# A change to a kernel

A Trainium2 kernel in raw Bass. Each change is traced through the code before it is run; then its result is given, and at the end why.

## The inputs

The reference program's inputs, by name, type and shape:

~~~text
L0_attn_x: float32 [4, 1024, 1024]
L0_attn_wq_w: float32 [1024, 1024]
L0_attn_wq_b: float32 [1024]
L0_attn_wk_w: float32 [1024, 256]
L0_attn_wk_b: float32 [256]
L0_attn_wv_w: float32 [1024, 256]
L0_attn_wv_b: float32 [256]
L0_attn_wo_w: float32 [1024, 1024]
L0_attn_wo_b: float32 [1024]
L0_ffn_router_w: float32 [4, 1024]
L0_ffn_A: float32 [4, 16, 1024]
L0_ffn_B: float32 [4, 1024, 16]
L0_c: float32 [4, 1024]
L0_wmod: float32 [1024, 6144]
~~~

## The kernel

This version passes the check below. Parts that the changes do not touch are left out, as marked.

~~~python
from contextlib import ExitStack
from dataclasses import dataclass
from typing import Any
import concourse.bass as bass
from concourse import mybir
ALU = mybir.AluOpType
ACT = mybir.ActivationFunctionType
F32 = mybir.dt.float32
F32R = mybir.dt.float32r
BF16 = mybir.dt.bfloat16
AX_X = mybir.AxisListType.X
P = 128
EPS = 1e-5
GATE_FLOOR = 0.25
def is_int(i, value):
    return isinstance(i, int) and i == value
@dataclass
class Ahead:
# ... lines 19 to 38 stand in the diff
    S = NTOK // NB
    KT = D // P
    NKV = w_k.shape[1]
    HD = 32
    REP = D // NKV
    G = NKV // HD
    E = 4
# ... lines 46 to 49 left out
    assert S == 2 * BLK and REP * HD == P and KT == 8 and NBLK == 8 and G == 8
    NIT = NB * G
    q_hi_d = nc.dram_tensor("q_hi_d", (NIT, P, S), F32, kind="Internal").ap()
    q_lo_d = nc.dram_tensor("q_lo_d", (NIT, P, S), F32, kind="Internal").ap()
    k_hi_d = nc.dram_tensor("k_hi_d", (NIT * HD, S), F32, kind="Internal").ap()
    k_lo_d = nc.dram_tensor("k_lo_d", (NIT * HD, S), F32, kind="Internal").ap()
    v_d = nc.dram_tensor("v_d", (NIT, P, S // P, HD), F32, kind="Internal").ap()
    att_d = nc.dram_tensor("att_d", (NIT, P, S), F32, kind="Internal").ap()
    mod_raw_d = nc.dram_tensor("mod_raw_d", (4, NB, D), F32, kind="Internal").ap()
    mod_gate_d = nc.dram_tensor("mod_gate_d", (4, NB, D), F32, kind="Internal").ap()
    with ExitStack() as whole:
        def keep(name, shape, dt):
            return whole.enter_context(nc.sbuf_tensor(name, shape, dt))
        def sem(name):
            return whole.enter_context(nc.semaphore(name))
        ident = keep("ident", [P, P], F32)
        q_at = -(-nc.sbuf_base // 32) * 32
        q_st = keep("q_st", [3 * HD + 2, 4, 2, S], F32R)
        k_at = q_at + 8 * S * 4
# ... lines 69 to 81 stand in the diff
                q_hi_d, q_lo_d, k_hi_d, k_lo_d, v_d, mod_raw_d, mod_gate_d, ahead, q_at, k_at, m_at)
        wo_hi = keep("wo_hi", [P, KT, D], F32R)
        wo_at = nc.sbuf_base
        wo_lo = keep("wo_lo", [P, KT, D], F32R)
        assert nc.sbuf_base == wo_at + KT * D * 4
        wo_f = nc.alloc_sbuf_tensor_at("wo_f", [P, KT, D], F32, offset=wo_at)
        attend(nc, w_o, ident, wo_hi, wo_lo, wo_f, q_hi_d, q_lo_d, k_hi_d, k_lo_d, v_d, att_d, ahead, two_sum)
        finish(nc, x, b_o, lora_in, lora_out, earlier_in, ident, wo_hi, wo_lo, att_d, mod_raw_d, mod_gate_d, out,
               s_ps, q_at, k_at)
def project(nc, x, w_q, w_k, w_v, b_q, b_k, b_v, c_t, w_mod, ident_in, ident,
            q_hi_d, q_lo_d, k_hi_d, k_lo_d, v_d, mod_raw_d, mod_gate_d, ahead, q_at, k_at, m_at):
    NTOK, D = x.shape
    NB = c_t.shape[2]
    KT = D // P
    NKV = w_k.shape[1]
    KVT = NKV // P
    HD = 32
    G = NKV // HD
# ... lines 100 to 103 left out
    QG, KG, VG = KT, KVT, BLK // P
# ... lines 105 to 116 left out
    MODULATE = {-1: [("rows", 0)], 3: [("mod", 0), ("rows", 1)], 11: [("mod", 1)]}
# ... lines 118 to 171 left out
    with ExitStack() as ctx:
        def sb(name, shape, dt):
            return ctx.enter_context(nc.sbuf_tensor(name, shape, dt))
        def sem(name):
            return ctx.enter_context(nc.semaphore(name))
# ... lines 177 to 206 left out
        m_ps = ahead.s_ps[:, 1, 0:512]
# ... lines 208 to 241 left out
        with nc.Block() as block:
            @block.sync
            def _(sp):
# ... lines 245 to 250 left out
                sp.dma_start(ident[:, :], ident_in).then_inc(small_in, 16)
# ... lines 252 to 254 left out
                def load(item):
# ... lines 256 to 270 left out
                    else:
                        ch = item[1]
                        rows = slice((ch % KT) * P, (ch % KT + 1) * P)
                        if ch < KT:
                            sp.dma_start(stage[:, slot, :], w_q[rows, :]).then_inc(stage_in[slot], 16)
                        else:
                            sp.dma_start(stage[:, slot, 0:NKV], w_k[rows, :]).then_inc(stage_in[slot], 16)
                            sp.dma_start(stage[:, slot, NKV:2 * NKV], w_v[rows, :]).then_inc(stage_in[slot], 16)
# ... lines 279 to 285 left out
                def do(i, b, par, evs, vec):
                    cols = slice(par * BLK, (par + 1) * BLK)
                    for ev in evs:
                        if ev == ("fetch", 0) and is_int(i, 0):
                            pass
                        elif ev[0] == "w":
                            if ev[1] + SLOTS < W_CHUNKS:
                                load(("w", ev[1] + SLOTS))
                        elif ev[0] == "fetch":
                            fetch(i * 2 + (2 + ev[1]))
                        elif ev[0] == "group" and ev[1] < QK:
                            g = ev[1]
                            if g < QG:
                                dst_hi = q_hi_d.rearrange("i p s -> (i p) s")
                                dst_lo = q_lo_d.rearrange("i p s -> (i p) s")
                                rows = bass.ds(b * (G * P) + g * P, P)
                            else:
                                dst_hi, dst_lo = k_hi_d, k_lo_d
                                rows = bass.ds(b * (G * HD) + (g - QG) * P, P)
                            sp.wait_ge(o_hi_done, i * QK + (g + 1))
                            sp.dma_start(dst_hi[rows, cols], o_hi[:, g % 2, :].bitcast(F32)).then_inc(qk_out[g % 2], 16)
                            sp.wait_ge(o_lo_done, i * QK + (g + 1))
                            sp.dma_start(dst_lo[rows, cols], o_lo[:, g % 2, :].bitcast(F32)).then_inc(qk_out[g % 2], 16)
                        elif ev[0] == "group":
# ... lines 310 to 312 left out
                            sp.dma_start(dst, v_f[:, v % 2, :].rearrange("p (i c) -> p i c", c=HD))\
                              .then_inc(v_out[v % 2], 16)
                        elif ev[0] == "pairs":
# ... lines 316 to 318 left out
                            for row, src in ((0, k_hi_d), (1, k_hi_d), (2, k_lo_d)):
                                sp.dma_start(ahead.k_st[row * HD:(row + 1) * HD, 0, :].bitcast(F32), src[0:HD, :])\
                                  .then_inc(ahead.k_in[0], 16)
                            for pair in range(3):
                                for row, src in ((0, q_hi_d), (1, q_lo_d), (2, q_hi_d)):
                                    sp.dma_start(ahead.q_st[row * HD:(row + 1) * HD, pair, :, :].bitcast(F32),
# ... lines 325 to 335 stand in the diff
                            sp.wait_ge(stage_used, vec * (2 * SLOTS) + (MOD_CHUNKS + ev[1] * SLOTS))
                            for s in range(SLOTS):
                                sp.dma_start(stage[:, s, :],
                                             w_mod_t[:, ev[1] * SLOTS + s, bass.ds(vec * D + 2 * D, D)])\
                                  .then_inc(stage_in[s], 16)
                        elif ev == ("mod", 1):
# ... lines 342 to 351 left out
            def _(act):
                act.wait_ge(small_in, 80)
                nc.scalar.activation(ce[:, :, :], cs[:, :, :], ACT.Exp, scale=-1.0).then_inc(c_exp, 1)
# ... lines 355 to 360 left out
                def do(i, b, par, evs, vec):
                    for ev in evs:
                        if ev[0] == "stats":
                            half = i * 2 + (2 + ev[1])
                            act.wait_ge(stats_done, half + 1)
                            nc.scalar.activation(std[:, :], mv[:, :, 1], ACT.Sqrt, bias=eps[:, 0:1])\
                              .then_inc(std_done, 1)
# ... lines 368 to 375 stand in the diff
                            hf, kt = ev[1:]
                            tile = tile_at(i, hf, kt)
                            if kt == 0 and hf == 0 and not is_int(i, -1):
# ... lines 379 to 382 left out
                        elif ev[0] == "group" and ev[1] < QK:
# ... lines 384 to 390 left out
            def _(pool):
                def weights(ch):
                    slot, kt = slot_of(("w", ch)), ch % KT
                    pool.wait_ge(w_hi_done, ch + 1)
                    nc.gpsimd.tensor_tensor(w_lo[:, kt, D:NW], stage[:, slot, 0:NW - D],
                                            w_hi[:, kt, D:NW].bitcast(F32),
                                            ALU.subtract).then_inc(wkv_lo_done, 1)
                def do(i, b, par, evs, vec):
                    for ev in evs:
                        if ev[0] == "turn":
# ... lines 401 to 404 left out
                            nc.gpsimd.tensor_tensor(h_lo[1 - par][:, kt, cols], h_f[:, bank_at(i, hf, kt), :],
                                                    h_hi[1 - par][:, kt, cols].bitcast(F32), ALU.subtract)\
                              .then_inc(h_lo_done, 1)
                        elif ev[0] == "w" and ev[1] >= KT:
                            weights(ev[1])
                        elif ev[0] == "group" and ev[1] < QK:
                            g = ev[1]
                            pool.wait_ge(o_hi_done, i * QK + (g + 1))
                            nc.gpsimd.tensor_tensor(o_lo[:, g % 2, :], o_f[:, g % 2, :],
                                                    o_hi[:, g % 2, :].bitcast(F32), ALU.subtract)\
# ... lines 415 to 418 left out
            def _(dve):
# ... lines 420 to 425 left out
                nc.vector.tensor_tensor(cr[:, :, :], cs[:, :, :], ce[:, :, :], ALU.mult).then_inc(c_step, 1)
# ... lines 427 to 429 left out
                def do(i, b, par, evs, vec):
                    for ev in evs:
# ... lines 432 to 470 left out
                        elif ev[0] == "w" and ev[1] < KT:
                            ch = ev[1]
                            dve.wait_ge(w_hi_done, ch + 1)
                            nc.vector.tensor_tensor(w_lo[:, ch, 0:D], stage[:, slot_of(ev), :],
                                                    w_hi[:, ch, 0:D].bitcast(F32), ALU.subtract)\
                              .then_inc(wq_lo_done, 1)
                        elif ev[0] == "turn":
# ... lines 478 to 484 left out
                            nc.vector.tensor_scalar(h_f[:, bank, :], t_ps[:, bank, 0:HALF],
                                                    scale1[:, kt, bass.ds(at, 1)], shift[:, kt, bass.ds(at, 1)],
                                                    ALU.mult, ALU.add).then_inc(h_ready, 1)
                        elif ev[0] == "group":
# ... lines 489 to 501 left out
                        elif ev[0] == "scores":
                            e = ev[1]
                            if e == 0:
                                nc.vector.memset(ahead.k_st[3 * HD:3 * HD + 2, :, :].bitcast(F32), 1.0)
                            dve.wait_ge(ahead.s_ready, e + 1)
                            nc.vector.tensor_reduce(ahead.mx[:, e // 16, e % 16:e % 16 + 1], ahead.s_ps[:, e % 2, :],
# ... lines 508 to 516 stand in the diff
                            nc.vector.tensor_copy(mrow[:, :], m_ps[:, 0:HALF]).then_inc(row_step, 1)
                            dve.wait_ge(row_step, vec * 3 + 1)
                            nc.vector.tensor_scalar(mmax[:, :], mrow[:, :], GATE_FLOOR, None, ALU.max)
# ... lines 520 to 522 left out
                            nc.vector.scalar_tensor_tensor(mmax[:, :], mrow[:, :], 0.0, mmax[:, :], ALU.is_ge, ALU.mult)
                            nc.vector.scalar_tensor_tensor(mmin[:, :], mrow[:, :], 0.0, mmin[:, :], ALU.is_lt, ALU.mult)\
# ... lines 525 to 530 left out
            def _(pe):
                pe.wait_ge(c_done, 1)
                def modulate(c, kt):
# ... lines 534 to 536 left out
                    for j in range(4):
                        last = nc.tensor.matmul((m_ps, m1_ps)[c][32 * j:32 * j + 32, 0:HALF], c_rep[:, kt, :],
# ... lines 539 to 541 left out
                def first_groups(kt):
                    pe.wait_ge(h_lo_done, 2 * kt + 2)
                    pe.wait_ge(wq_lo_done, kt + 1)
                    for g in range(OBANKS):
                        for n, (h, w) in enumerate(((h_hi, w_hi), (h_hi, w_lo), (h_lo, w_hi))):
# ... lines 547 to 550 left out
                def do(i, b, par, evs, vec):
                    for ev in evs:
                        if ev[0] == "turn":
# ... lines 554 to 559 left out
                            for t in range(HT):
                                last = nc.tensor.transpose(t_ps[:, bank_at(i, hf, kt), t * P:(t + 1) * P],
                                                           normed(i, hf)[:, t, kt * P:(kt + 1) * P], ident[:, :])
                            last.then_inc(turned, 1)
                        elif ev == ("modulate", 0):
                            for kt in range(KT):
                                modulate(0, kt)
                        elif ev[0] == "modulate":
                            modulate(1, ev[2])
                        elif ev[0] == "shift":
                            c = ev[1]
                            pe.wait_ge(mod_step, 3 * c + 1)
                            for part in range(2):
                                last = nc.tensor.transpose((m_ps, m1_ps)[c][:, (2 + part) * P:(3 + part) * P],
                                                           o_f[:, 0, (2 * c + part) * P:(2 * c + part + 1) * P],
                                                           ident[:, :])
                            last.then_inc(mod_step, 1)
                        elif ev[0] == "first":
                            first_groups(ev[1])
                        elif ev[0] == "scores":
                            e = ev[1]
                            pair, jj, t = e // 16, e // KT % 2, e % KT
                            if e == 0:
                                pe.wait_ge(row_ready, NB)
                                pe.wait_ge(ahead.k_in[0], 48)
                            if e % 16 == 0:
# ... lines 586 to 603 stand in the diff
                            g = ev[1]
                            if g == 0:
                                pe.wait_ge(h_lo_done, i * (2 * KT) + 2 * KT)
# ... lines 607 to 610 left out
                            for kt in range(KT):
                                for n, (h, w) in enumerate(((h_hi, w_hi), (h_hi, w_lo), (h_lo, w_hi))):
# ... lines 613 to 622 left out
                        elif ev[0] == "mod":
                            part = ev[1]
                            if part == 0 and not (is_int(vec, 0)):
                                pe.wait_ge(row_ready, vec)
                            for s in range(SLOTS):
                                pe.wait_ge(stage_in[s], vec * 32 + (stage_base[s] + 16 * (part + 1)))
                                for j in range(4):
                                    last = nc.tensor.matmul(m_ps[32 * j:32 * j + 32, 0:HALF],
                                                            c_rep[:, part * SLOTS + s, :],
                                                            stage[:, s, j * HALF:(j + 1) * HALF],
                                                            start=(part == 0 and s == 0),
                                                            stop=(part == 1 and s == SLOTS - 1))
# ... lines 635 to 638 left out
def attend(nc, w_o, ident, wo_hi, wo_lo, wo_f, q_hi_d, q_lo_d, k_hi_d, k_lo_d, v_d, att_d, ahead, two_sum):
    NIT, _, S = q_hi_d.shape
    HD = 32
    REP = P // HD
    KT = w_o.shape[0] // P
    D = w_o.shape[1]
    SCALE = float(HD) ** -0.5
    QW = 512
    NQW = S // QW
    HEADS = REP // NQW
    NPAIR = NIT * REP // HEADS
    NKT = S // P
    STEPS = NKT
    TILES = STEPS * REP
    STACK = 3 * HD
    ROWS = STACK + 2
    QR = 4
    NS = HEADS * NKT
    ADDED = (0, 1, 2, 5, 6, 7)
    SUMS = len(ADDED) - 1
    LATE = (6, 7)
    TWO = 3
    TWO_STEPS = (5, 6, 7)
# ... lines 662 to 668 stand in the diff
    START_STEPS = [3, 3, 2, 2, 2, 2, 2, 2]
    assert sum(START_STEPS) == len(START_PLAN)
    STEADY_PLAN = [(1, e) for e in range(NS // 2, NS)] + [(2, e) for e in range(NS // 2)]
    def below(i, value):
        return isinstance(i, int) and i < value
    def beside(pair, slot, s):
        if is_int(pair, 0):
            at = sum(START_STEPS[:s])
            part = START_PLAN[at:at + START_STEPS[s]]
        else:
            part = STEADY_PLAN[2 * s:2 * s + 2]
        return [(pair + by, (slot + by) % QR, e) for by, e in part
                if not isinstance(pair, int) or pair + by < NPAIR]
    with ExitStack() as ctx:
        def sb(name, shape, dt):
            return ctx.enter_context(nc.sbuf_tensor(name, shape, dt))
        def ps(name, shape):
# ... lines 686 to 692 stand in the diff
        ones = sb("ones", [P, HD], F32)
        num_sb = sb("num_sb", [P, 2, QW], F32)
        den_t = sb("den_t", [P, QW // 32, 32], F32)
        rden_c = sb("rden_c", [P, QW // 32], F32)
        rden = sb("rden", [P, QW], F32)
        a_sb = sb("a_sb", [P, 2, QW], F32)
# ... lines 699 to 705 stand in the diff
        wo_in = [sem(f"wo_in{k}") for k in range(2)]
        wo_hi_done = sem("wo_hi_done")
        consts = sem("consts")
# ... lines 709 to 718 left out
        den_taken = sem("den_taken")
# ... lines 720 to 722 left out
        def pairs(eng, do):
            for pair in range(QR):
                do(pair, pair, pair // 2)
            with eng.Fori(1, NPAIR // QR - 1) as n:
                for slot in range(QR):
                    do(n * QR + slot, slot, n * 2 + slot // 2)
            for pair in range(NPAIR - QR, NPAIR):
                do(pair, pair % QR, pair // 2)
        with nc.Block() as block:
            @block.sync
            def _(sp):
                def load_q(pair, slot):
                    for row, src in ((0, q_hi_d), (1, q_lo_d), (2, q_hi_d)):
                        sp.dma_start(q_st[row * HD:(row + 1) * HD, slot, :, :].bitcast(F32),
                                     src.rearrange("i (j d) s -> (i j) d s", d=HD)[bass.ds(pair * HEADS, HEADS)]
                                     .rearrange("j d s -> d j s")).then_inc(q_in[slot], 16)
                def load_k(it, u):
                    for row, src in ((0, k_hi_d), (1, k_hi_d), (2, k_lo_d)):
                        sp.dma_start(k_st[row * HD:(row + 1) * HD, u, :].bitcast(F32), src[bass.ds(it * HD, HD), :])\
                          .then_inc(k_in[u], 16)
                def load_v(it, u):
# ... lines 744 to 754 stand in the diff
                        sp.dma_start(att_d.rearrange("i p s -> (i p) s")[bass.ds(pair * (HEADS * HD), HEADS * HD),
                                                                         h * QW:(h + 1) * QW],
                                     a_sb[h * HEADS * HD:(h + 1) * HEADS * HD, par, :]).then_inc(a_out[par], 16)
# ... lines 758 to 761 left out
                def do(pair, slot, it):
                    u = slot // 2
                    if is_int(pair, 1):
                        for part in range(2):
                            ks = slice(part * KT // 2, (part + 1) * KT // 2)
                            sp.dma_start(wo_f[:, ks, :], w_o.rearrange("(k p) n -> p k n", p=P)[:, ks])\
                              .then_inc(wo_in[part], 16)
                    if not below(pair, 1):
# ... lines 770 to 772 left out
                    if below(pair, NPAIR - QR + 1) or not isinstance(pair, int):
                        load_q(pair + (QR - 1), (slot + QR - 1) % QR)
                    if slot % 2 == 1 and not is_int(it, NIT - 1):
                        if not below(pair, 2):
                            sp.wait_ge(num_done, (pair - 1) * STEPS)
                        load_v(it + 1, 1 - u)
                    if not below(pair, 2):
                        store(pair - 2, slot % 2)
                    if not is_int(pair, NPAIR - 1):
                        put_max(pair + 1, (slot + 1) % QR)
                pairs(sp, do)
                store(NPAIR - 2, NPAIR % 2)
                store(NPAIR - 1, (NPAIR - 1) % 2)
                for u in range(2):
                    sp.wait_ge(a_out[u], 16 * NQW * NPAIR // 2)
            @block.gpsimd
            def _(pool):
                nc.gpsimd.memset(ones[:, :], 1.0).then_inc(consts, 1)
                def join(pair, par):
                    pool.wait_ge(sum_done, pair * SUMS + SUMS)
                    pool.wait_ge(two_done, pair * REP + REP)
# ... lines 794 to 797 left out
                def do(pair, slot, it):
                    if not below(pair, 1):
                        join(pair - 1, (slot - 1) % 2)
                    total = p_sum[:, slot % 2, :, :]
                    for n, kt in enumerate(ADDED[1:]):
                        if is_int(pair, NPAIR - 1) and kt in LATE:
                            continue
                        pool.wait_ge(exp_done, pair * TILES + (kt * REP + REP))
                        if n == 0:
                            if not below(pair, 2):
# ... lines 808 to 813 left out
                        if kt == DIVIDE_AFTER and not below(pair, 2):
                            divide(pair - 2, slot % 2)
                def divide(pair, par):
                    pool.wait_ge(rden_step, pair * 2 + 2)
                    pool.wait_ge(num_taken, pair + 1)
                    if not below(pair, 2):
                        pool.wait_ge(a_out[par], (pair - par) * (8 * NQW))
                    nc.gpsimd.tensor_tensor(a_sb[:, par, :], rden[:, :], num_sb[:, par, :], ALU.mult).then_inc(a_ready, 1)
                pairs(pool, do)
                divide(NPAIR - 2, NPAIR % 2)
                divide(NPAIR - 1, (NPAIR - 1) % 2)
            @block.scalar
            def _(act):
# ... lines 827 to 837 stand in the diff
                        act.wait_ge(a_ready, pair - 1)
                    nc.scalar.copy(num_sb[:, par, :], num_ps[:, :]).then_inc(num_taken, 1)
                def do(pair, slot, it):
                    for s in range(STEPS):
                        if not below(pair, 1):
# ... lines 843 to 845 left out
                            else:
                                act.wait_ge(two_done, (pair - 1) * REP + REP)
                        if isinstance(pair, int) and s in SPLIT_AT.get(pair, {}):
                            split(SPLIT_AT[pair][s])
                        for c in range(REP):
                            act.wait_ge(st_ready, pair * TILES + (s * REP + c + 1))
                            nc.scalar.activation(p_t[:, s, c, :], st_ps[:, c % 2, :], ACT.Exp, scale=SCALE)\
# ... lines 853 to 860 stand in the diff
            def _(dve):
                def maximum(pair, slot, e):
                    if e == 0 and not below(pair, 2):
                        dve.wait_ge(m_turned, pair - 1)
# ... lines 865 to 876 stand in the diff
                        dve.wait_ge(joined, pair * 16)
                    nc.vector.tensor_reduce(two_sum[:, c, :], p_t[:, TWO:TWO + 2, c, :].rearrange("p s q -> p q s"),
                                            AX_X, ALU.add).then_inc(two_done, 1)
                def divide(pair, piece):
                    if piece == 0:
                        dve.wait_ge(sum_used, pair + 1)
                        if is_int(pair, NPAIR - 1):
                            dve.wait_ge(two_used, 1)
                        nc.vector.transpose(den_t[:, :, :].rearrange("p c r -> p (c r)"), den_ps[:, :])\
                          .then_inc(den_taken, 1)
                    elif piece == 1:
                        dve.wait_ge(den_taken, pair + 1)
                        nc.vector.reciprocal(rden_c[:, :], den_t[:, :, 0]).then_inc(rden_step, 1)
                    else:
                        dve.wait_ge(rden_step, pair * 2 + 1)
                        if not below(pair, 1):
# ... lines 893 to 895 left out
                def split(k):
                    dve.wait_ge(wo_hi_done, k + 1)
# ... lines 898 to 909 stand in the diff
                            maximum(*item)
                        if is_int(pair, NPAIR - 1):
                            split(s)
                pairs(dve, do)
                add_two(NPAIR - 1, REP - 1)
                for pair in (NPAIR - 2, NPAIR - 1):
# ... lines 916 to 918 left out
            def _(pe):
                pe.wait_ge(consts, 1)
                def entry(pair, slot, e, n):
                    if e == 0 and n == 0:
                        pe.wait_ge(q_in[slot], (pair - slot) * (48 // QR) + 48)
                        if slot % 2 == 0:
                            pe.wait_ge(k_in[slot // 2], (pair - slot) * (48 // QR) + 48)
                    if n == 0 and not (is_int(pair, 0) and e < 2):
                        pe.wait_ge(max_done, pair * NS + (e - 1))
                    jj, t = e // NKT, e % NKT
                    part = nc.tensor.matmul(s_ps[:, e % 2, n * QW:(n + 1) * QW],
                                            q_st[0:STACK, slot, jj, t * P:(t + 1) * P],
                                            k_st[0:STACK, slot // 2, n * QW:(n + 1) * QW],
# ... lines 932 to 951 stand in the diff
                def add_num(pair, slot, s):
                    pe.wait_ge(exp_done, pair * TILES + (s * REP + REP))
                    if s == 0:
                        if slot % 2 == 0:
                            pe.wait_ge(v_in[slot // 2], (pair - slot) * (16 // QR) + 16)
                        if not below(pair, 1):
                            pe.wait_ge(num_taken, pair)
                    for c in range(REP):
                        last = nc.tensor.matmul(num_ps[c * HD:(c + 1) * HD, :], v_sb[:, slot // 2, s, :],
                                                p_t[:, s, c, :], start=s == 0, stop=s == NKT - 1)
                    last.then_inc(num_done, 1)
                def add_sum(pair, par):
                    last = is_int(pair, NPAIR - 1)
                    if last:
                        pe.wait_ge(sum_done, pair * SUMS + SUMS - len(LATE))
# ... lines 967 to 976 stand in the diff
                    done.then_inc(sum_used, 1)
                def add_two(pair):
                    pe.wait_ge(two_done, pair * REP + REP)
                    for c in range(REP):
                        nc.tensor.matmul(den_ps[c * HD:(c + 1) * HD, :], ones[:, :], two_sum[:, c, :],
                                         start=False, stop=False)
                    for kt in LATE:
                        for c in range(REP):
                            done = nc.tensor.matmul(den_ps[c * HD:(c + 1) * HD, :], ones[:, :], p_t[:, kt, c, :],
                                                    start=False, stop=kt == LATE[-1])
                    done.then_inc(two_used, 1)
                def after(pair, slot, s):
                    return (pair, slot, s + 1) if s < STEPS - 1 else (pair + 1, (slot + 1) % QR, 0)
                def do(pair, slot, it):
                    for s in range(STEPS):
                        before = (pair, slot, s - 1) if s else (pair - 1, (slot - 1) % QR, STEPS - 1)
                        if not (below(pair, 1) and s == 0):
# ... lines 994 to 1001 stand in the diff
                        coming = after(pair, slot, s)
                        last = is_int(pair, NPAIR - 1) and s == STEPS - 1
# ... lines 1004 to 1016 left out
                add_num(NPAIR - 1, QR - 1, STEPS - 1)
                add_sum(NPAIR - 1, (NPAIR - 1) % 2)
                add_two(NPAIR - 1)
def finish(nc, x, b_o, lora_in, lora_out, earlier_in, ident, wo_hi, wo_lo, att_d, mod_raw_d, mod_gate_d, out,
           s_ps, q_at, k_at):
    NTOK, D = x.shape
    KT = D // P
    NB = mod_raw_d.shape[1]
    G = att_d.shape[0] // NB
    E = 4
# ... lines 1027 to 1033 left out
    with ExitStack() as ctx:
        def sb(name, shape, dt):
            return ctx.enter_context(nc.sbuf_tensor(name, shape, dt))
        def at(name, shape, dt, offset):
            return nc.alloc_sbuf_tensor_at(name, shape, dt, offset=offset)
        def ps(name, shape):
            return ctx.enter_context(nc.psum_tensor(name, shape, F32))
        def sem(name):
            return ctx.enter_context(nc.semaphore(name))
# ... lines 1043 to 1134 left out
        with nc.Block() as block:
# ... lines 1136 to 1184 left out
            def _(pool):
                def do(slot, b, t):
                    now = tile_of(slot, b, t, 0)
                    if now:
# ... lines 1189 to 1191 left out
                        nc.gpsimd.tensor_tensor(a_lo[:, u, :, :], a_f[:, u, :, :], a_hi[:, u, :, :].bitcast(F32),
                                                ALU.subtract).then_inc(a_lo_done, 1)
# ... lines 1194 to 1200 left out
                    if isinstance(slot, int) and 2 <= slot < 2 + NB:
# ... lines 1202 to 1207 left out
                        nc.gpsimd.tensor_tensor(up_lo[0:ER, bb, :], up_f[0:ER, :], up_hi[0:ER, bb, :].bitcast(F32),
                                                ALU.subtract).then_inc(up_step, 1)
# ... lines 1210 to 1212 left out
            def _(act):
                def do(slot, b, t):
# ... lines 1215 to 1231 left out
                    if now:
# ... lines 1233 to 1235 left out
                        for kt in range(KT):
                            last = nc.scalar.activation(h_t[:, tt % 2, kt, :], t_ps[:, kt * P:(kt + 1) * P],
                                                        ACT.Identity, bias=batch(shift2, bb)[:, kt:kt + 1],
                                                        scale=batch(scale2, bb)[:, kt:kt + 1])
# ... lines 1240 to 1251 left out
            def _(dve):
# ... lines 1253 to 1259 left out
                def do(slot, b, t):
                    now = tile_of(slot, b, t, 2)
                    if now:
# ... lines 1263 to 1269 left out
                        nc.vector.tensor_tensor(xs, xs, batch(ga, bb), ALU.mult).then_inc(ln_step, 1)
# ... lines 1271 to 1298 left out
                    if mids:
# ... lines 1300 to 1311 left out
                        rows = logit.unsqueeze(2).broadcast_to([P, E, E])
# ... lines 1313 to 1316 left out
                        nc.vector.tensor_scalar(low[:, :], logit, top[:, 0:1], None, ALU.subtract).then_inc(low_ready, 1)
# ... lines 1318 to 1459 left out
~~~

## The check

Each version is built for the chip and then run in the instruction-level simulator with its race detector on. The run must end, and the outputs must be finite and agree with the reference within bounds. A version can fail by a data race, a semaphore race, a deadlock, NaN or inf, wrong values, a read of memory that it has not written, or a refusal by the build. The simulator fills memory that was never written with NaN and refuses most reads of bytes that still belong to an earlier tile.

## Change 1, to the kernel above

~~~diff
--- before.py
+++ after.py
@@ -19,20 +19,26 @@
     q_st: Any
     k_st: Any
     mx: Any
-    m_hi: Any
-    m_lo: Any
+    m_parts: Any
+    m_t: Any
+    m_rows: Any
     s_ps: Any
     q_in: Any
     k_in: Any
     s_ready: Any
     max_done: Any
     m_turned: Any
+    m_ready: Any
     m_hi_done: Any
     m_lo_done: Any
     m_in: Any
     qk_out: Any
     v_out: Any
 AHEAD = 22
+def put_row(sp, q_st, slot, m_rows, landed):
+    rows = q_st[96:98, slot, :, :].bitcast(F32).rearrange("h j (t b r) -> h b (j t) r", b=4, r=32)
+    for b in range(4):
+        sp.dma_start(rows[:, b, :, :], m_rows[32 * b:32 * b + 32, :].bitcast(F32)).then_inc(landed, 16)
 def adaln_block(nc, x, w_q, w_k, w_v, w_o, b_q, b_k, b_v, b_o, lora_in, lora_out, c_t, w_mod, ident_in, earlier_in, out):
     NTOK, D = x.shape
     NB = c_t.shape[2]
@@ -69,13 +75,15 @@
         k_st = keep("k_st", [3 * HD + 2, 2, S], F32R)
         two_sum = keep("two_sum", [P, 4, 512], F32)
         m_at = k_at + 2 * S * 4 + 4 * 512 * 4
-        m_hi = keep("m_hi", [16, P], F32R)
-        m_lo = keep("m_lo", [16, P], F32R)
-        assert nc.sbuf_base == m_at + 2 * P * 4
+        m_parts = keep("m_parts", [P, 32], F32R)
+        m_t = keep("m_t", [P, 32], F32)
+        m_rows = keep("m_rows", [P, 32], F32R)
         mx = keep("mx", [P, 2, 16], F32)
+        keep("c_room", [P, 128], F32)
+        assert nc.sbuf_base == m_at + 8 * 32 * 4
         s_ps = whole.enter_context(nc.psum_tensor("s_ps", [P, 2, S], F32))
-        ahead = Ahead(q_st, k_st, mx, m_hi, m_lo, s_ps, [sem(f"q_in{u}") for u in range(4)],
-                      [sem(f"k_in{u}") for u in range(2)], sem("s_ready"), sem("max_done"), sem("m_turned"),
+        ahead = Ahead(q_st, k_st, mx, m_parts, m_t, m_rows, s_ps, [sem(f"q_in{u}") for u in range(4)],
+                      [sem(f"k_in{u}") for u in range(2)], sem("s_ready"), sem("max_done"), sem("m_turned"), sem("m_ready"),
                       sem("m_hi_done"), sem("m_lo_done"), sem("m_in"),
                       [sem(f"qk_out{s}") for s in range(2)], [sem(f"v_out{s}") for s in range(2)])
         project(nc, x, w_q, w_k, w_v, b_q, b_k, b_v, c_t, w_mod, ident_in, ident,
@@ -325,11 +333,8 @@
                                                  src.rearrange("i (j d) s -> (i j) d s", d=HD)[2 * pair:2 * pair + 2]
                                                  .rearrange("j d s -> d j s")).then_inc(ahead.q_in[pair], 16)
                         elif ev[0] == "negate":
-                            sp.wait_ge(ahead.m_lo_done, 1)
-                            for n, part in enumerate((ahead.m_hi, ahead.m_lo)):
-                                sp.dma_start(ahead.q_st[3 * HD + n:3 * HD + n + 1, 0, :, :].bitcast(F32)
-                                             .rearrange("o j s -> o (j s)"), part[:, :].bitcast(F32))\
-                                  .then_inc(ahead.m_in, 16)
+                            sp.wait_ge(ahead.m_ready, 1)
+                            put_row(sp, ahead.q_st, 0, ahead.m_rows, ahead.m_in)
                         elif ev[0] == "rows":
                             if ev == ("rows", 0) and is_int(vec, 0):
                                 sp.wait_ge(wkv_lo_done, KT)
@@ -368,8 +373,8 @@
                         elif ev[0] == "w":
                             weights(ev[1])
                         elif ev[0] == "negate":
-                            act.wait_ge(ahead.m_turned, 1)
-                            nc.scalar.activation(ahead.m_hi[:, :], ahead.s_ps[0:16, 0, 0:P], ACT.Copy, scale=-1.0)\
+                            act.wait_ge(ahead.max_done, 16)
+                            nc.scalar.activation(ahead.m_parts[:, 0:16], ahead.mx[:, 0, :], ACT.Copy, scale=-1.0)\
                               .then_inc(ahead.m_hi_done, 1)
                             nc.scalar.activation(std[:, 0:1], eps[:, 0:1], ACT.Exp)
                         elif ev[0] == "turn":
@@ -508,9 +513,14 @@
                                                     AX_X, ALU.max).then_inc(ahead.max_done, 1)
                         elif ev[0] == "negate":
                             dve.wait_ge(ahead.m_hi_done, 1)
-                            nc.vector.scalar_tensor_tensor(ahead.m_lo[:, :], ahead.s_ps[0:16, 0, 0:P], -1.0,
-                                                           ahead.m_hi[:, :].bitcast(F32), ALU.mult, ALU.subtract)\
-                              .then_inc(ahead.m_lo_done, 1)
+                            nc.vector.scalar_tensor_tensor(ahead.m_parts[:, 16:32], ahead.mx[:, 0, :], -1.0,
+                                                           ahead.m_parts[:, 0:16].bitcast(F32), ALU.mult,
+                                                           ALU.subtract).then_inc(ahead.m_lo_done, 1)
+                            dve.wait_ge(ahead.m_lo_done, 1)
+                            nc.vector.transpose(ahead.m_t[:, :], ahead.m_parts[:, :].bitcast(F32))\
+                              .then_inc(ahead.m_turned, 1)
+                            dve.wait_ge(ahead.m_turned, 1)
+                            nc.vector.tensor_copy(ahead.m_rows[:, :], ahead.m_t[:, :]).then_inc(ahead.m_ready, 1)
                         elif ev == ("mod", 1):
                             dve.wait_ge(stage_used, vec * (2 * SLOTS) + (MOD_CHUNKS + 2 * SLOTS))
                             dve.wait_ge(row_out, vec * (16 * 8))
@@ -586,18 +596,12 @@
                                 pe.wait_ge(ahead.q_in[pair], 48)
                             if e >= 2:
                                 pe.wait_ge(ahead.max_done, e - 1)
-                            if e == AHEAD - 2:
-                                pe.wait_ge(ahead.m_lo_done, 1)
                             for n in range(2):
                                 last = nc.tensor.matmul(ahead.s_ps[:, e % 2, n * BLK:(n + 1) * BLK],
                                                         ahead.q_st[0:3 * HD, pair, jj, t * P:(t + 1) * P],
                                                         ahead.k_st[0:3 * HD, 0, n * BLK:(n + 1) * BLK],
                                                         start=True, stop=True)
                             last.then_inc(ahead.s_ready, 1)
-                        elif ev[0] == "negate":
-                            pe.wait_ge(ahead.max_done, AHEAD - 3)
-                            nc.tensor.matmul(ahead.s_ps[0:16, 0, 0:P], ahead.mx[:, 0, :], ident[:, :],
-                                             start=True, stop=True).then_inc(ahead.m_turned, 1)
                         elif ev[0] == "group" and is_int(i, 0) and ev[1] < OBANKS:
                             pass
                         elif ev[0] == "group":
@@ -662,7 +666,7 @@
     SUM_STEP = 7
     DIVIDE_STEPS = (1, 2, 3)
     DIVIDE_AFTER = 2
-    TURN_STEP = 5
+    NEGATE_STEP = 4
     SPLIT_AT = {1: {2: 0, 4: 1, 6: 2}, 2: {2: 3, 4: 4, 6: 5}, 3: {2: 6, 4: 7}}
     assert KT == NKT and NS == 16 and sorted(ADDED + (TWO, TWO + 1)) == list(range(NKT))
     START_PLAN = [(1, e) for e in range(AHEAD - NS, NS)] + [(2, e) for e in range(NS // 2)]
@@ -686,7 +690,8 @@
             return ctx.enter_context(nc.psum_tensor(name, shape, F32))
         def sem(name):
             return ctx.enter_context(nc.semaphore(name))
-        q_st, k_st, mx, m_hi, m_lo, s_ps = ahead.q_st, ahead.k_st, ahead.mx, ahead.m_hi, ahead.m_lo, ahead.s_ps
+        q_st, k_st, mx, s_ps = ahead.q_st, ahead.k_st, ahead.mx, ahead.s_ps
+        m_parts, m_t, m_rows, m_ready = ahead.m_parts, ahead.m_t, ahead.m_rows, ahead.m_ready
         v_sb = sb("v_sb", [P, 2, NKT, HD], F32)
         p_t = sb("p_t", [P, NKT, REP, QW], F32)
         p_sum = sb("p_sum", [P, 2, REP, QW], F32)
@@ -699,7 +704,6 @@
         st_ps = ps("st_ps", [P, 2, QW])
         num_ps = ps("num_ps", [P, QW])
         den_ps = ps("den_ps", [P, QW])
-        m_ps = den_ps[0:NS, 0:P]
         q_in, k_in, s_ready, max_done = ahead.q_in, ahead.k_in, ahead.s_ready, ahead.max_done
         m_turned, m_hi_done, m_lo_done, m_in = ahead.m_turned, ahead.m_hi_done, ahead.m_lo_done, ahead.m_in
         v_in = [sem(f"v_in{u}") for u in range(2)]
@@ -744,11 +748,8 @@
                     sp.dma_start(v_sb[:, u, :, :], v_d.rearrange("i p t c -> (i p) t c")[bass.ds(it * P, P)])\
                       .then_inc(v_in[u], 16)
                 def put_max(pair, slot):
-                    sp.wait_ge(m_lo_done, pair + 1)
-                    for n, part in enumerate((m_hi, m_lo)):
-                        sp.dma_start(q_st[STACK + n:STACK + n + 1, slot, :, :].bitcast(F32)
-                                     .rearrange("o j s -> o (j s)"), part[:, :].bitcast(F32))\
-                          .then_inc(m_in, 16)
+                    sp.wait_ge(m_ready, pair + 1)
+                    put_row(sp, q_st, slot, m_rows, m_in)
                 def store(pair, par):
                     sp.wait_ge(a_ready, pair + 1)
                     for h in range(NQW):
@@ -827,11 +828,11 @@
                 def split(k):
                     act.wait_ge(wo_in[k // (KT // 2)], 16)
                     nc.scalar.copy(wo_hi[:, k, :], wo_f[:, k, :]).then_inc(wo_hi_done, 1)
-                def max_hi(pair):
-                    act.wait_ge(m_turned, pair + 1)
-                    if not is_int(pair, 0):
-                        act.wait_ge(m_in, pair * 32)
-                    nc.scalar.activation(m_hi[:, :], m_ps, ACT.Copy, scale=-1.0).then_inc(m_hi_done, 1)
+                def max_hi(pair, slot):
+                    act.wait_ge(max_done, pair * NS + NS)
+                    act.wait_ge(m_turned, pair)
+                    nc.scalar.activation(m_parts[:, 0:NS], mx[:, slot % 2, :], ACT.Copy, scale=-1.0)\
+                      .then_inc(m_hi_done, 1)
                 def take_num(pair, par):
                     act.wait_ge(num_done, pair * STEPS + STEPS)
                     if not below(pair, 2):
@@ -853,8 +854,8 @@
                               .then_inc(exp_done, 1)
                             if c == 1 and s == 0 and not below(pair, 1):
                                 take_num(pair - 1, (slot - 1) % 2)
-                            if c == 1 and s == TURN_STEP and not is_int(pair, NPAIR - 1):
-                                max_hi(pair + 1)
+                            if c == REP - 1 and s == NEGATE_STEP and not is_int(pair, NPAIR - 1):
+                                max_hi(pair + 1, (slot + 1) % QR)
                 pairs(act, do)
                 take_num(NPAIR - 1, (NPAIR - 1) % 2)
             @block.vector
@@ -865,12 +866,17 @@
                     dve.wait_ge(s_ready, pair * NS + (e + 1))
                     nc.vector.tensor_reduce(mx[:, slot % 2, e:e + 1], s_ps[:, e % 2, :], AX_X, ALU.max)\
                       .then_inc(max_done, 1)
-                def max_lo(pair):
+                def max_lo(pair, slot):
                     dve.wait_ge(m_hi_done, pair + 1)
-                    if not is_int(pair, 0):
-                        dve.wait_ge(m_in, pair * 32)
-                    nc.vector.scalar_tensor_tensor(m_lo[:, :], m_ps, -1.0, m_hi[:, :].bitcast(F32), ALU.mult,
-                                                   ALU.subtract).then_inc(m_lo_done, 1)
+                    nc.vector.scalar_tensor_tensor(m_parts[:, NS:2 * NS], mx[:, slot % 2, :], -1.0,
+                                                   m_parts[:, 0:NS].bitcast(F32), ALU.mult, ALU.subtract)\
+                      .then_inc(m_lo_done, 1)
+                def turn_max(pair):
+                    dve.wait_ge(m_lo_done, pair + 1)
+                    nc.vector.transpose(m_t[:, :], m_parts[:, :].bitcast(F32)).then_inc(m_turned, 1)
+                    dve.wait_ge(m_turned, pair + 1)
+                    dve.wait_ge(m_in, pair * 64)
+                    nc.vector.tensor_copy(m_rows[:, :], m_t[:, :]).then_inc(m_ready, 1)
                 def add_two(pair, c):
                     dve.wait_ge(exp_done, pair * TILES + ((TWO + 1) * REP + c + 1))
                     if c == 0 and not below(pair, 1):
@@ -898,12 +904,14 @@
                     nc.vector.tensor_tensor(wo_lo[:, k, :], wo_f[:, k, :], wo_hi[:, k, :].bitcast(F32), ALU.subtract)
                 def do(pair, slot, it):
                     for s in range(STEPS):
-                        if s == TURN_STEP + 1 and not is_int(pair, NPAIR - 1):
-                            max_lo(pair + 1)
+                        if s == NEGATE_STEP + 1 and not is_int(pair, NPAIR - 1):
+                            max_lo(pair + 1, (slot + 1) % QR)
                         if s == 0 and not below(pair, 1):
                             add_two(pair - 1, REP - 1)
                         if s in TWO_STEPS:
                             add_two(pair, TWO_STEPS.index(s))
+                        if s == NEGATE_STEP + 1 and not is_int(pair, NPAIR - 1):
+                            turn_max(pair + 1)
                         if s in DIVIDE_STEPS and not below(pair, 2):
                             divide(pair - 2, DIVIDE_STEPS.index(s))
                         for item in beside(pair, slot, s):
@@ -932,20 +940,12 @@
                                             start=True, stop=True)
                     if n == NQW - 1:
                         part.then_inc(s_ready, 1)
-                def turn_max(pair, slot):
-                    pe.wait_ge(max_done, pair * NS + NS)
-                    if is_int(pair, 1):
-                        pe.wait_ge(m_lo_done, 1)
-                    elif not below(pair, 3):
-                        pe.wait_ge(den_taken, pair - 2)
-                    nc.tensor.matmul(m_ps, mx[:, slot % 2, :], ident[:, :], start=True, stop=True)\
-                      .then_inc(m_turned, 1)
                 def scores(pair, slot, s, c):
                     h, jj = c // HEADS, c % HEADS
                     if not (below(pair, 1) and s == 0 and c < 2):
                         pe.wait_ge(exp_done, pair * TILES + (s * REP + c - 1))
                     if s == 0 and c == 0:
-                        pe.wait_ge(m_in, pair * 32 + 32)
+                        pe.wait_ge(m_in, pair * 64 + 64)
                     nc.tensor.matmul(st_ps[:, c % 2, :], k_st[:, slot // 2, s * P:(s + 1) * P],
                                      q_st[:, slot, jj, h * QW:(h + 1) * QW], start=True, stop=True)\
                       .then_inc(st_ready, 1)
@@ -967,10 +967,8 @@
                         pe.wait_ge(den_taken, NPAIR - 1)
                     else:
                         pe.wait_ge(joined, pair * 16 + 16)
-                        if is_int(pair, NPAIR - 2):
-                            pe.wait_ge(den_taken, NPAIR - 2)
-                        else:
-                            pe.wait_ge(m_lo_done, pair + 3)
+                        if not below(pair, 1):
+                            pe.wait_ge(den_taken, pair)
                     for c in range(REP):
                         done = nc.tensor.matmul(den_ps[c * HD:(c + 1) * HD, :], ones[:, :], p_sum[:, par, c, :],
                                                 start=True, stop=not last)
@@ -994,8 +992,6 @@
                             add_num(*before)
                         if s == SUM_STEP and not below(pair, 1):
                             add_sum(pair - 1, (slot - 1) % 2)
-                        if s == TURN_STEP and not is_int(pair, NPAIR - 1):
-                            turn_max(pair + 1, (slot + 1) % QR)
                         scores(pair, slot, s, 2)
                         scores(pair, slot, s, 3)
                         halves = [(item, n) for item in beside(pair, slot, s) for n in range(NQW)]
~~~

### Trace

1. Hunks in order.
- `Ahead`: `m_hi`/`m_lo` give way to `m_parts`, `m_t`, `m_rows`, with a new semaphore `m_ready`. `put_row` is new: four DMAs into `q_st[96:98, slot]`.
- Allocation: three [128,32] tensors, then `mx`, then `c_room`; a new size assert.
- Project: SP, ACT and DVE `negate` rewritten, PE `negate` removed, along with the `m_lo_done` wait at `e == AHEAD - 2`.
- Attend constants and names: `NEGATE_STEP = 4`, `m_ps` over `den_ps` gone.
- Attend SP: `put_max` waits `m_ready`.
- Attend ACT: `max_hi` reads `mx` at step 4.
- Attend DVE: `max_lo`, then new `turn_max`, at step 5.
- Attend PE: `turn_max` gone, `m_in` counted by 64, `add_sum` waits `den_taken`.

2. Allocation. Per partition: `m_parts` 128 B, `m_t` 128, `m_rows` 128, `mx` 2*16*4 = 128, `c_room` 512. The sum is 1024 = 8*32*4, so the assert holds. The old total was 1024 + 128, so later tensors move down by 128 B and no space is added.

3. Does something in `project` share these bytes? `m_at` is passed there and its use is left out. The old assert bounded that region at 1024 B, and `c_room` suggests the setup for `c`. `mx` now lies inside it, and its first write is the reduce of score 0. Suppose the tenant is `c_rep`, read by PE in `modulate` and `mod`. PE runs `pe.wait_ge(row_ready, NB)` before score 0, and the `mod` event of vector v waits only for `row_ready` at v, so all vectors are complete by then. DVE writes `mx` after `dve.wait_ge(ahead.s_ready, e + 1)`, which a later PE matmul raises. Those readers precede the write. The placement itself stays unseen, as do the extents `finish` builds from `q_at` and `k_at`.

4. What does the transpose produce? The Trainium skill states that VectorE transposes 32x32 blocks independently. For [128,32] there are four blocks: `m_t[32b+c, r] = m_parts[32b+r, c]`. The printed `divide` relies on the same layout: it transposes `den_ps` and takes `den_t[:, :, 0]`. Column c is h*16+e, with h = 0 for hi and 1 for lo, and e = jj*8+t.

5. Does `put_row` put these where the matmul reads? The destination splits s into t (8), b (4), r (32), and `(j t)` merges because 8*128 = 1024 equals the j step. For b = 1 the source is partitions 32..63, in order c then r. The destination order is h (2), jt (16), r (32). Element c = 17, r = 5 goes to partition 97, j 0, t 1, s = 128+32+5 = 165. It came from query partition 37 of score e = 1, which is `t * P + 37` = 165. Both sides hold 1024 elements. The shapes [2,16,32] and [32,32] differ, but the old copy also paired [1,2048] with [16,128]. Each side takes its partitions from dim 0, as the access rule for DMA needs.

6. Operand legality. ACT Copy goes SBUF to SBUF with F32R output. `scalar_tensor_tensor` reads `mx` and `m_parts[:, 0:16]`, both starting at partition 0, so no quadrant difference arises, and its output columns 16:32 are disjoint from its input. The transpose has 4-byte types on both sides. `tensor_copy` writes F32R values that are already rounded, so hi and lo survive. All 32 columns of `m_parts` are written before the transpose, so no NaN enters.

7. Project order. DVE reduces scores 0..19 and then meets `negate`; the exact list is left out, but the old PE waits (`max_done` at 19, `m_lo_done` before score 20) place it there. ACT waits `max_done` 16, which is exactly all of `mx[:, 0, :]`; scores 16 onward write `mx[:, 1, :]`. On DVE, lo waits `m_hi_done` 1, transpose waits `m_lo_done` 1, copy waits `m_turned` 1. The Trainium skill warns that a same-engine read after write needs a wait, and each has one. SP waits `m_ready` 1. Score 20 no longer shares `s_ps[:, 0, :]` with a transposed maximum and still waits `max_done` 19, whose count covers score 18's read. The removed PE wait guarded nothing else printed.

8. Attend, pair 0. The start plan has 10 items of pair 1 (e = 6..15) over steps 0..3 (3+3+2+2), so `max_done` reaches 32 by step 3. `max_hi(1, 1)` at step 4 waits 1*16+16 = 32 and `m_turned` 1, the latter protecting `m_parts`. `max_lo(1)` waits `m_hi_done` 2. `turn_max(1)` waits `m_lo_done` 2, then `m_turned` 2, then `m_in` 64, and raises `m_ready` to 2. `put_max(1)` waits 2, and pair 1's scores wait `m_in` 128. All counts agree.

9. Middle pair p = 10. Steps 0..3 finish pair 11's e 8..15, giving `max_done` 192 = 11*16+16. Step 4 starts pair 12 in `mx[:, 0]`, last used for pair 10; `maximum` waits `m_turned` 11, raised by pair 10's transpose during pair 9, after both readers of that `mx`. Pair 11's `mx[:, 1]` is untouched until pair 13, whose `m_turned` 12 wait covers it.

10. Can `m_t` or `m_rows` be overwritten early? Copy p raised `m_ready` to p+1, its four DMAs brought `m_in` to 64(p+1), PE scores of p waited for that, ACT's exponentials followed, then `max_hi(p+1)` and `m_hi_done`. Hence DVE's next transpose comes after the old copy, and `dve.wait_ge(m_in, pair * 64)` protects `m_rows` itself. Four DMAs share one semaphore, but the wait takes the whole 64 and no fifth can be in flight.

11. Is there a cycle? ACT at step 4 waits for DVE's step 3 reductions, which need PE's step 3 entries; those entries wait on `max_done` two scores back. DVE at step 5 waits for ACT after tile (4,3), whose scores PE issues before the step 4 entries. PE's step 5 entries need DVE's step 4 work only. Every edge points backward.

12. `den_ps`. It is now only the denominator bank. `add_sum(p)` runs at step 7 of pair p+1 and waits `den_taken` p, raised by `divide(p-1, 0)` at step 1 of that pair on DVE. For p = 0 the bank has no earlier reader inside this block. The last pair keeps its `den_taken, NPAIR - 1` wait. No bank conflict is printed.

13. Last trip: pair NPAIR-1 skips negate on ACT and DVE and `put_max` on SP together, so the totals match. With NIT = 8*NB the parity of slots holds, and the loop body uses Python integers for `slot`.

14. Weighing: no fault was found. The riskiest new access is `mx` laid inside the region at `m_at`; for PE readers it is closed by `pe.wait_ge(row_ready, NB)` followed by `s_ready`. The remaining doubts are left-out placements and the builder's treatment of the `put_row` shapes. The forecast is a pass.

Verdict before the run: it passes the check (chance of passing: 81 in 100).

### Result

The version passed the check. It also gave the right result on a Trainium2 chip.

## Why change 1 passed

A near version read memory that it had not written, or went out of bounds:

~~~text
RuntimeError: Attempt to read data for sbuf tensor q_st (id: 7) accessed memory that's potentially conflicting with
  - q_f_49 (line 73, 
~~~

From that version to this one (the hunks that bear on the fault; 7 others are left out):

~~~diff
--- before.py
+++ after.py
@@ -35,8 +36,8 @@
     v_out: Any
 AHEAD = 22
-def put_row(sp, q_f, slot, m_t, landed):
-    rows = q_f[96:98, slot, :, :].rearrange("h j (t b r) -> h b (j t) r", b=4, r=32)
+def put_row(sp, q_st, slot, m_rows, landed):
+    rows = q_st[96:98, slot, :, :].bitcast(F32).rearrange("h j (t b r) -> h b (j t) r", b=4, r=32)
     for b in range(4):
-        sp.dma_start(rows[:, b, :, :], m_t[32 * b:32 * b + 32, :]).then_inc(landed, 16)
+        sp.dma_start(rows[:, b, :, :], m_rows[32 * b:32 * b + 32, :].bitcast(F32)).then_inc(landed, 16)
 def adaln_block(nc, x, w_q, w_k, w_v, w_o, b_q, b_k, b_v, b_o, lora_in, lora_out, c_t, w_mod, ident_in, earlier_in, out):
     NTOK, D = x.shape
@@ -71,5 +72,4 @@
         q_at = -(-nc.sbuf_base // 32) * 32
         q_st = keep("q_st", [3 * HD + 2, 4, 2, S], F32R)
-        q_f = nc.alloc_sbuf_tensor_at("q_f", [3 * HD + 2, 4, 2, S], F32, offset=q_at)
         k_at = q_at + 8 * S * 4
         k_st = keep("k_st", [3 * HD + 2, 2, S], F32R)
@@ -333,6 +334,6 @@
                                                  .rearrange("j d s -> d j s")).then_inc(ahead.q_in[pair], 16)
                         elif ev[0] == "negate":
-                            sp.wait_ge(ahead.m_turned, 1)
-                            put_row(sp, ahead.q_f, 0, ahead.m_t, ahead.m_in)
+                            sp.wait_ge(ahead.m_ready, 1)
+                            put_row(sp, ahead.q_st, 0, ahead.m_rows, ahead.m_in)
                         elif ev[0] == "rows":
                             if ev == ("rows", 0) and is_int(vec, 0):
@@ -744,6 +749,6 @@
                       .then_inc(v_in[u], 16)
                 def put_max(pair, slot):
-                    sp.wait_ge(m_turned, pair + 1)
-                    put_row(sp, ahead.q_f, slot, m_t, m_in)
+                    sp.wait_ge(m_ready, pair + 1)
+                    put_row(sp, q_st, slot, m_rows, m_in)
                 def store(pair, par):
                     sp.wait_ge(a_ready, pair + 1)
~~~

The riskiest place is the row of maxima that four DMAs put under the queries. `put_row` addresses it as `q_st[96:98, slot, :, :].bitcast(F32)`, and PE's `scores` reads `q_st[:, slot, jj, h * QW:(h + 1) * QW]`. Writer and reader use one tensor, so the rows are written bytes of `q_st` itself.

The near version gave the same bytes a second tensor: `q_f = nc.alloc_sbuf_tensor_at("q_f", [3 * HD + 2, 4, 2, S], F32, offset=q_at)`. Both of its `put_row` calls wrote through that name. Its message refuses a read of `q_st` as potentially conflicting with `q_f_49 (line 73`, and the hunk's numbering puts the `q_f` allocation at line 73. The message names the read tensor but not the instruction; the `scores` matmul is the likely one. The rule comes from the check and the message: most reads of bytes last written under another tensor's name are refused.

The order also holds. SP waits `m_ready` at `pair + 1`, `put_row` adds 4 * 16 = 64, and PE waits `pair * 64 + 64` before the first `scores`. Whether the alias would have harmed a chip was not run.

The trace in hindsight. Step 5 carries most of the outcome: its layout recounts correctly (165 = 128 + 32 + 5, 1024 elements on each side), and it follows the writes into `q_st`. It did not ask under which tensor name the row is written, the point on which the near version failed. Steps 8 to 10 rightly recount the semaphores (32, 64, 128, 192). Step 3 rested on a guess that `c_rep` is the tenant at `m_at`, and step 7 on a left-out event list. The result settles for the simulator the doubts about the region at `m_at` and the differing `put_row` shapes; the chip run gave the right result too.

To carry over. When a change moves a DMA's write into a buffer that an engine reads at another dtype, check that it writes a `bitcast` of the tensor being read and not a second tensor allocated at the same offset: this simulator refuses most reads of bytes that were written under the other tensor's name.
